# A change to a kernel

A Trainium2 kernel in Tile for eight cores. Each change is traced through the code before it is run; then its result is given, and at the end why.

## The inputs

From the reference program:

~~~python
kernel_name = 'mk_sandwich_d1_jaxref_r8_cbb9bd'
_drawn_inputs = setup_float32
def setup_float32(seed: int=0):
    np.random.seed(seed)
    _w = jnp.asarray
    def _L0_attn_setup():
        import jax, jax.numpy as jnp
        import numpy as np
        B, S, E, H = (2, 256, 512, 32)
        D = E // H
        ROPE_BASE = 10000.0
        MASK_VAL = -66504.0
        def _rope(x, cos, sin):
            x1, x2 = jnp.split(x, 2, axis=-1)
            return jnp.concatenate([x1 * cos - x2 * sin, x2 * cos + x1 * sin], axis=-1)
        key = jax.random.key(0)
        k1, k2, k3, k4, k5 = jax.random.split(key, 5)
        return {'hidden_states': jax.random.normal(k1, (B, S, E), dtype=jnp.float32), 'qkv_w': jax.random.normal(k2, (E, 3 * E), dtype=jnp.float32) * 0.02, 'qkv_b': jax.random.normal(k3, (3 * E,), dtype=jnp.float32) * 0.02, 'out_w': jax.random.normal(k4, (E, E), dtype=jnp.float32) * 0.02, 'out_b': jax.random.normal(k5, (E,), dtype=jnp.float32) * 0.02}
    _L0_attn_in = _L0_attn_setup()
    def _L0_ffn_setup():
        import jax, jax.numpy as jnp
        import numpy as np
        H = 512
        I = 256
        E = 16
        TOPK = 4
        SI = 256
        key = jax.random.key(0)
        ks = jax.random.split(key, 9)
        s = 0.02
        return {'hidden_states': jax.random.normal(ks[0], (2, 256, H), dtype=jnp.float32), 'gate_w': jax.random.normal(ks[1], (E, H), dtype=jnp.float32) * s, 'bias': jnp.zeros((E,), dtype=jnp.float32), 'Wg': jax.random.normal(ks[2], (E, I, H), dtype=jnp.float32) * s, 'Wu': jax.random.normal(ks[3], (E, I, H), dtype=jnp.float32) * s, 'Wd': jax.random.normal(ks[4], (E, H, I), dtype=jnp.float32) * s, 'Sg': jax.random.normal(ks[5], (SI, H), dtype=jnp.float32) * s, 'Su': jax.random.normal(ks[6], (SI, H), dtype=jnp.float32) * s, 'Sd': jax.random.normal(ks[7], (H, SI), dtype=jnp.float32) * s}
    _L0_ffn_in = _L0_ffn_setup()
    _d = {'L0_attn_hidden_states': _L0_attn_in['hidden_states'], 'L0_attn_qkv_w': _L0_attn_in['qkv_w'], 'L0_attn_qkv_b': _L0_attn_in['qkv_b'], 'L0_attn_out_w': _L0_attn_in['out_w'], 'L0_attn_out_b': _L0_attn_in['out_b'], 'L0_ffn_gate_w': _L0_ffn_in['gate_w'], 'L0_ffn_bias': _L0_ffn_in['bias'], 'L0_ffn_Wg': _L0_ffn_in['Wg'], 'L0_ffn_Wu': _L0_ffn_in['Wu'], 'L0_ffn_Wd': _L0_ffn_in['Wd'], 'L0_ffn_Sg': _L0_ffn_in['Sg'], 'L0_ffn_Su': _L0_ffn_in['Su'], 'L0_ffn_Sd': _L0_ffn_in['Sd']}
    _x0 = _d['L0_attn_hidden_states']
    _d['L0_attn_hidden_states'] = jax.random.normal(jax.random.fold_in(jax.random.key(0), 1), (2, 512, 512), dtype=_x0.dtype)
    del _x0
    return _d
def setup_float32(seed=0):
    import zlib
    import numpy as np
    out = dict(_drawn_inputs(seed))
    spreads = {'L0_ffn_bias': (0.0, 0.1)}
    factors = {}
    for name, (base, spread) in spreads.items():
        noise = np.random.default_rng([zlib.crc32(name.encode()), seed]).standard_normal(out[name].shape)
        drawn = base * np.exp(spread * noise) if base else spread * noise
        out[name] = jnp.asarray(drawn.astype(out[name].dtype))
    for name, factor in factors.items():
        out[name] = (out[name] * factor).astype(out[name].dtype)
    return out
def setup_inputs():
    return {k: jnp.asarray(v).astype(jnp.bfloat16) for k, v in setup_float32(0).items()}
~~~

## The kernel

This version passes the check below. Lines that stand in the diff are not repeated here, as marked.

~~~python
import numpy as np
import ml_dtypes
from concourse import mybir
import concourse.bass as bass
AF = mybir.ActivationFunctionType
ALU = mybir.AluOpType
AX = mybir.AxisListType
BF = mybir.dt.bfloat16
F32 = mybir.dt.float32
ALL = ("core_a", "core_b", "hbm")
GROUPS = [list(range(8))]
def input_shard_spec():
    return {
        "L0_ffn_Wg": (ALL, None, None),
        "L0_ffn_Wu": (ALL, None, None),
        "L0_ffn_Wd": (ALL, None, None),
    }
def _consts():
    bf = ml_dtypes.bfloat16
    ident = np.eye(128, dtype=np.float32)
    p = np.arange(128)
    mask = np.where(p[None, :] > p[:, None], -66504.0, 0.0)
    row0 = np.zeros((128, 128))
    row0[0, :] = 1.0
    keep = (p[None, :] >= p[:, None]).astype(np.float32)
    ind = (p[:, None] // 32 == np.arange(4)[None, :]).astype(np.float32)
    d = p % 32
    mats = []
    for hb in range(2):
        head = 4 * hb + p // 32
        spread = ((p[:, None] == (16 * head + d)[None, :]) & (d < 16)[None, :]).astype(np.float32)
        src = np.where(d < 8, 16 * head + d + 8, 16 * head + d - 8)
        turn = ((p[:, None] == src[None, :]) & (d < 16)[None, :]) * np.where(d < 8, -1.0, 1.0)[None, :]
        mats += [spread, turn]
    cb = np.concatenate([ident, mask, row0, keep] + mats + [ind], axis=1).astype(bf)
    half = 8
    inv = (1.0 / np.float32(10000.0) ** (np.arange(half, dtype=np.float32) / np.float32(half))).astype(np.float32)
    ang = np.arange(512, dtype=np.float32)[:, None] * inv[None, :]
    cos, sin = np.cos(ang).T, np.sin(ang).T
    tab = np.zeros((128, 1025), dtype=np.float32)
    tab[:, 0:512] = 0.5 * cos[p % 8]
    tab[:, 512:1024] = 0.5 * sin[p % 8]
    tab[:, 1024] = np.where(p % 32 == 16, -1.0, 0.0)
    return cb, tab.astype(np.float32)
def kernel(tc, ins, outs):
    nc = tc.nc
    V, A, P, T = nc.vector, nc.scalar, nc.gpsimd, nc.tensor
    x = ins["L0_attn_hidden_states"]
    Wqkv, bqkv = ins["L0_attn_qkv_w"], ins["L0_attn_qkv_b"]
    Wo, bo = ins["L0_attn_out_w"], ins["L0_attn_out_b"]
    gate_w, gbias = ins["L0_ffn_gate_w"], ins["L0_ffn_bias"]
    Wg, Wu, Wd = ins["L0_ffn_Wg"], ins["L0_ffn_Wu"], ins["L0_ffn_Wd"]
    Sg, Su, Sd = ins["L0_ffn_Sg"], ins["L0_ffn_Su"], ins["L0_ffn_Sd"]
    out = outs[0]
    cb_np, tab_np = _consts()
    cb_d = nc.inline_tensor(cb_np, name="cbf")
    tab_d = nc.inline_tensor(tab_np, name="tabf")
    pid_s = nc.sync.partition_id()
    b4 = nc.sync.snap((pid_s // 4) * 4)
    own = nc.sync.snap(pid_s)
    hg = nc.sync.snap((pid_s % 4) * 128)
    with tc.sbuf_pool(name="w", bufs=1) as wp, tc.sbuf_pool(name="k", bufs=1) as kp, \
            tc.sbuf_pool(name="d", bufs=2) as dp, tc.psum_pool(name="big", bufs=2) as big, \
            tc.psum_pool(name="sm", bufs=1) as sm:
        def bigt():
            return big.tile([128, 2, 512], F32, name="bigt")
        def smt(shape=(128, 512), dt=F32, tag="att"):
            return sm.tile(list(shape), dt, name="ps_" + tag, tag=tag, bufs=2 if tag == "att" else 1)
        cb = wp.tile([128, 1028], BF, name="cb")
        tab = wp.tile([128, 1025], F32, name="tab")
        xx = wp.tile([128, 8, 512], BF, name="xx")
        xb, xn = xx[:, 0:4, :], xx[:, 4:8, :]
        wq = wp.tile([128, 4, 3, 128], BF, name="wq")
        bq = wp.tile([1, 3, 128], BF, name="bq")
        wgu = wp.tile([128, 2, 2, 2, 512], BF, name="wgu")
        wgn, wun = wgu[:, 0], wgu[:, 1]
        wdn = wp.tile([128, 2, 4, 256], BF, name="wdn")
        wo = wp.tile([128, 4, 512], BF, name="wo")
        bo_s = wp.tile([128, 512], BF, name="bo_s")
        xo = wp.tile([64, 2, 512], BF, name="xo")
        gw = wp.tile([16, 512], BF, name="gw")
        gb = wp.tile([64, 16], BF, name="gb")
        sdn = wp.tile([128, 4, 256], BF, name="sdn")
        nc.scalar.dma_start(out=cb[:], in_=cb_d[:])
        nc.scalar.dma_start(out=tab[:], in_=tab_d[:])
        xr = x.rearrange("b (q p) e -> p (b q) e", p=128)
        for q in range(4):
            nc.sync.dma_start(out=xb[:, q, :], in_=xr[:, bass.ds(b4 + q, 1), :])
        wr = Wqkv.rearrange("(k p) (s c) -> p k s c", p=128, s=3)
        br = bqkv.rearrange("(o s c) -> o s c", o=1, s=3)
        for s in range(3):
            nc.sync.dma_start(out=wq[:, :, s, :], in_=wr[:, :, s, bass.ds(hg, 128)])
        nc.sync.dma_start(out=bq[:], in_=br[:, :, bass.ds(hg, 128)])
        for e in range(2):
            nc.sync.dma_start(out=wgn[:, e], in_=Wg[e].rearrange("(i p) h -> p i h", p=128))
            nc.sync.dma_start(out=wun[:, e], in_=Wu[e].rearrange("(i p) h -> p i h", p=128))
            nc.sync.dma_start(out=wdn[:, e], in_=Wd[e].rearrange("(k p) i -> p k i", p=128))
        V.memset(bo_s[:], 0.0)
        nc.sync.dma_start(out=wo[:], in_=Wo.rearrange("(k p) n -> p k n", p=128))
        nc.sync.dma_start(out=bo_s[0:1, :], in_=bo.rearrange("(o c) -> o c", o=1))
        xor = x.rearrange("b (h s j) e -> b j h s e", h=2, s=8)
        for b in range(2):
            for h in range(2):
                nc.sync.dma_start(out=xo[32 * b:32 * b + 32, h, :], in_=xor[b, :, h, bass.ds(own, 1), :])
        nc.sync.dma_start(out=gw[:], in_=gate_w[:, :])
        nc.sync.dma_start(out=gb[:], in_=gbias[:].partition_broadcast(64))
        nc.sync.dma_start(out=sdn[:], in_=Sd.rearrange("(k p) i -> p k i", p=128))
        ident, mask, row0, keep = (cb[:, 128 * i:128 * i + 128] for i in range(4))
        spread = (cb[:, 512:640], cb[:, 768:896])
        turn = (cb[:, 640:768], cb[:, 896:1024])
        ind = cb[:, 1024:1028]
        ones = wp.tile([1, 128], BF, name="ones")
        V.memset(ones[:], 1.0)
        mh = wp.tile([128, 1], F32, name="mh")
        V.memset(mh[:], -0.5)
        warm = wp.tile([128, 512], BF, name="warm", tag="cwb0")
        V.memset(warm[:], 0.0)
        wps = smt(tag="tok")
        for _ in range(24):
            T.matmul(wps[:], lhsT=warm[:, 0:128], rhs=warm[:], start=True, stop=True)
        def ln_stats(src, name):
            p = src.shape[0]
            st = kp.tile([p, 6], F32, name=name + "_st")
            mv = kp.tile([p, 2], F32, name=name + "_mv")
            rs = kp.tile([p, 1], F32, name=name + "_rs")
            ve = kp.tile([p, 1], F32, name=name + "_ve")
            V.bn_stats(out=st[:], in_=src)
            V.bn_aggr(out=mv[:], in_=st[:])
            V.tensor_scalar(out=ve[:], in0=mv[:, 1:2], scalar1=1e-5, scalar2=None, op0=ALU.add)
            P.tensor_tensor(out=rs[:], in0=ve[:], in1=mh[:p, :], op=ALU.pow)
            return mv, rs
        xnT = wp.tile([128, 4, 512], BF, name="xnT", tag="r2")
        stats = [ln_stats(xb[:, q, :], f"ln1_{q}") for q in range(4)]
        for q in range(4):
            mv, rs = stats[q]
            V.tensor_scalar(out=xn[:, q, :], in0=xb[:, q, :], scalar1=mv[:, 0:1], scalar2=rs[:, 0:1],
                            op0=ALU.subtract, op1=ALU.mult)
            tp = smt((128, 4, 128), BF)
            for e in range(4):
                T.transpose(tp[:, e, :], xn[:, q, 128 * e:128 * e + 128], ident)
            A.copy(out=xnT[:, :, 128 * q:128 * q + 128], in_=tp[:])
        bc = wp.tile([128, 2], F32, name="bc")
        bps = smt((128, 130), tag="tok")
        for s in range(2):
            T.matmul(bps[:, s:s + 1], lhsT=bq[:, s, :], rhs=ones[:, 0:1], start=True, stop=True)
        T.matmul(bps[:, 2:130], lhsT=ones[:], rhs=bq[:, 2, :], start=True, stop=True)
        V.tensor_copy(out=bc[:], in_=bps[:, 0:2])
        bvb = wp.tile([128, 128], F32, name="bvb")
        V.tensor_copy(out=bvb[:], in_=bps[:, 2:130])
        gwT = wp.tile([128, 4, 16], BF, name="gwT")
        sgT = wp.tile([128, 2, 4, 128], BF, name="sgT")
        suT = wp.tile([128, 2, 4, 128], BF, name="suT")
        sdT = wp.tile([128, 2, 512], BF, name="sdT")
        cnt = [0]
        def tr4(dst, srcs, tag="att"):
            tp = smt((128, 4, 128), BF, tag=tag)
            for k in range(4):
                T.transpose(tp[:, k, :], srcs[k], ident)
            eng = V.tensor_copy if cnt[0] % 2 else A.copy
            cnt[0] += 1
            eng(out=dst, in_=tp[:])
        def prep_gate():
            tp = smt((128, 4, 16), BF, tag="att")
# ... lines 164 to 179 stand in the diff
            e, nm, ib = units[n]
            src = {"g": wgn, "u": wun, "d": wdn}[nm]
            if e == 0:
                m = xb[:, ib, :] if nm == "d" else wp.tile([128, 512], BF, name=f"m{nm}{ib}")[:]
            elif nm == "d":
                m = wdn[:, 0].rearrange("p k c -> p (k c)")[:, 512 * ib:512 * ib + 512]
            else:
                m = src[:, 0, ib, :]
            if nm == "d":
                srcs = [src[:, e, k, 128 * ib:128 * ib + 128] for k in range(4)]
            else:
                srcs = [src[:, e, ib, 128 * k:128 * k + 128] for k in range(4)]
            tr4(m.rearrange("p (k c) -> p k c", c=128), srcs, tag="f" if n % 2 else "tok")
            mine[units[n]] = m
        every = [wp.tile([128, 8, 512], BF, name="all%d%s%d" % u) for u in units]
        fin = wp.tile([128, 8, 512], BF, name="fin")
        crs = [wp.tile([128, 8, 32], BF, name=f"cr{h}") for h in range(2)]
        WA = {u: t_ for u, t_ in zip(units, every)}
        def gather_unit(n):
            inc = main.remote_dma_broadcast_einops(every[n][:], mine[units[n]], remote_sem=main.sems[n], local_sem=main.sems[14],
                                                   repeat="R p c -> S p R c")
            main.wait_inc(main.sems[n], inc, acquire=[every[n][:]])
        def send(hf):
            inc = main.remote_dma_broadcast_einops(crs[hf][:], cT[hf][:], remote_sem=main.sems[12 + hf], rearrange="R p S c -> S p R c")
            main.wait_inc(main.sems[12 + hf], inc, acquire=[crs[hf][:]])
            return crs[hf]
        def all_left():
            main.wait_inc(main.sems[14], 12 * nc.gpsimd.remote_dma_broadcast_local_sem_inc,
                          acquire_for_writing=[mine[u] for u in units], block_collective=True)
        for n in range(6):
            prep_unit(n)
        with tc.collective(replica_groups=GROUPS, shared_outs=[t_[:] for t_ in every + crs + [fin]], sems=17, stream="m") as main:
            for n in range(5):
                gather_unit(n)
        qS = wp.tile([128, 2, 512], BF, name="qS")
        kF = wp.tile([128, 2, 512], BF, name="kF")
        vE = wp.tile([128, 4, 8, 17], BF, name="vE")
        V.memset(vE[:], 1.0)
        ab = wp.tile([128, 2, 2], F32, name="ab")
        for s in (1, 0):
            ps = smt()
            for k in range(4):
                T.matmul(ps[:], lhsT=wq[:, k, s, :], rhs=xnT[:, k, :], start=(k == 0), stop=(k == 3))
            pc = dp.tile([128, 2, 512], BF, name="pc", tag="pc")
            for c in range(2):
                V.scalar_tensor_tensor(out=pc[:, c, :], in0=ps[:], scalar=bc[:, s:s + 1], in1=tab[:, 512 * c:512 * c + 512],
                                       op0=ALU.add, op1=ALU.mult)
            rp = bigt()
            for hb in range(2):
                T.matmul(rp[:, hb, :], lhsT=spread[hb], rhs=pc[:, 0, :], start=True, stop=False)
                T.matmul(rp[:, hb, :], lhsT=turn[hb], rhs=pc[:, 1, :], start=False, stop=True)
                if s == 0:
                    A.copy(out=qS[:, hb, :], in_=rp[:, hb, :])
                else:
                    A.activation(out=kF[:, hb, :], in_=rp[:, hb, :], func=AF.Identity, bias=tab[:, 1024:1025], scale=1.0)
        for t in range(4):
            ps = smt()
            for k in range(4):
# ... lines 238 to 289 stand in the diff
            V.memset(mx[:], 0.0)
            for i in range(4):
                n = 128 * (i + 1)
                for pr in range(4):
                    hb, r0 = pr // 2, 64 * (pr % 2)
                    ps = bigt()
                    for u in range(2):
                        r = r0 + 32 * u
                        T.matmul(ps[:, u, 0:n], lhsT=qS[r:r + 32, hb, 128 * i:128 * i + 128], rhs=kF[r:r + 32, hb, 0:n],
                                 start=True, stop=False)
                    for u in range(2):
                        T.matmul(ps[:, u, 128 * i:n], lhsT=ident, rhs=mask, start=False, stop=True)
                    c0 = 64 * pr + 16
                    V.tensor_reduce(out=mx[:, i, c0:c0 + 33:32], in_=ps[:, :, 0:n], axis=AX.X, op=ALU.max)
            pm = bigt()
            for hb in range(2):
                for i in range(4):
# ... lines 307 to 351 stand in the diff
            V.tensor_tensor(out=sc[:], in0=sg[:], in1=gb[:], op=ALU.add)
            m8 = dp.tile([64, 8], F32, name="m8")
            V.max(out=m8[:], in_=sc[:])
            sm4 = dp.tile([64, 1], F32, name="sm4")
            V.reduce_sum(out=sm4[:], in_=m8[:, 0:4], axis=AX.X)
            V.tensor_scalar(out=sm4[:], in0=sm4[:], scalar1=1e-20, scalar2=None, op0=ALU.add)
            ri = dp.tile([64, 1], F32, name="ri")
            V.reciprocal(out=ri[:], in_=sm4[:])
            m4 = dp.tile([64, 8], F32, name="m4")
            V.tensor_copy(out=m4[:, 0:4], in_=m8[:, 0:4])
            V.tensor_copy(out=m4[:, 4:8], in_=m8[:, 0:1].to_broadcast([64, 4]))
            rp = dp.tile([64, 16], F32, name="rp")
            V.match_replace(out=rp[:], in_to_replace=m4[:], in_values=sc[:], imm_value=1e30)
            pk = dp.tile([64, 16], F32, name="pk")
            V.tensor_scalar(out=pk[:], in0=rp[:], scalar1=1e29, scalar2=ri[:, 0:1], op0=ALU.is_ge, op1=ALU.mult)
            cw = dp.tile([64, 16], BF, name="cw")
# ... lines 368 to 373 stand in the diff
            for q in range(2):
                ps = smt((128, 8, 64), tag="tok")
                for e in range(8):
# ... lines 377 to 440 stand in the diff
                V.tensor_reduce(out=ab[:, s, hb:hb + 1], in_=t_[:, hb, :], axis=AX.X, op=ALU.max, apply_absolute_value=True)
        pb = wp.tile([128, 2], BF, name="pb")
        V.tensor_tensor(out=pb[:], in0=ab[:, 0, :], in1=ab[:, 1, :], op=ALU.mult)
        bnd = smt((1, 8), tag="tok")
        for hb in range(2):
            T.matmul(bnd[:, 4 * hb:4 * hb + 4], lhsT=pb[:, hb:hb + 1], rhs=ind, start=True, stop=True)
        okh = wp.tile([1, 8], F32, name="okh")
        V.tensor_scalar(out=okh[:], in0=bnd[:], scalar1=60.0, scalar2=None, op0=ALU.is_le)
        oki = wp.tile([1, 1], mybir.dt.int32, name="oki")
        V.tensor_reduce(out=oki[:], in_=okh[:], axis=AX.X, op=ALU.min)
        ok = nc.values_load(oki[:, 0:1], engines=(mybir.EngineType.PE, mybir.EngineType.Activation, mybir.EngineType.DVE),
                            min_val=0, max_val=1)
# ... lines 453 to 471 stand in the diff
~~~

## The check

Each version is built for the chip and then run in the instruction-level simulator with its race detector on. The run must end, and the outputs must be finite and agree with the reference within bounds. A version can fail by a data race, a semaphore race, a deadlock, NaN or inf, wrong values, a read of memory that it has not written, or a refusal by the build. The simulator fills memory that was never written with NaN and refuses most reads of bytes that still belong to an earlier tile. Tile gives a tile its slot at its first write; tiles of one tag take their slots in the order in which the code first writes them, while other ready work may be reordered; a deadlock over slots is found when the kernel is built. The race detector takes semaphore waits and drains, with what follows from them, as order. Queue order serves between TensorE's matmuls and transposes, except in the row-tile case below; on another engine it does not order a compute instruction's write after an earlier compute instruction's read, whatever the distance. It also counts as data races, when nothing orders them, two engines on one PSUM bank and 32-partition quadrant, reads included; two matmuls from different row tiles of one tiling mode into one bank and quadrant; and two Pool instructions in which different Q7 cores both read or both write the same 16 partitions, the cores being counted from each operand's start partition. A wait on an engine's compute instruction covers its earlier compute instructions. Most reads of SBUF or PSUM bytes last written under another tensor's name are refused, padding included.

## Change 1, to the kernel above

~~~diff
--- before.py
+++ after.py
@@ -164,16 +164,20 @@
             for k in range(4):
                 T.transpose(tp[:, k, :], gw[:, 128 * k:128 * k + 128], ident[0:16, 0:16])
             V.tensor_copy(out=gwT[:], in_=tp[:])
-        def prep_rest():
+        def load_rest():
             sgu = wp.tile([128, 2, 2, 512], BF, name="sgu", tag="r2")
             sgn, sun = sgu[:, 0], sgu[:, 1]
             nc.sync.dma_start(out=sgn, in_=Sg.rearrange("(i p) h -> p i h", p=128))
             nc.sync.dma_start(out=sun, in_=Su.rearrange("(i p) h -> p i h", p=128))
+            return sgn, sun
+        def prep_rest(sgn, sun):
             for (n, t_) in ((sgn, sgT), (sun, suT)):
                 for ib in range(2):
-                    tr4(t_[:, ib, :, :], [n[:, ib, 128 * k:128 * k + 128] for k in range(4)])
+                    tr4(t_[:, ib, :, :], [n[:, ib, 128 * k:128 * k + 128] for k in range(4)], tag="f")
+                    yield
             for ib in range(2):
-                tr4(sdT[:, ib, :].rearrange("p (k c) -> p k c", c=128), [sdn[:, k, 128 * ib:128 * ib + 128] for k in range(4)])
+                tr4(sdT[:, ib, :].rearrange("p (k c) -> p k c", c=128), [sdn[:, k, 128 * ib:128 * ib + 128] for k in range(4)], tag="f")
+                yield
         units = [(e, nm, ib) for e in range(2) for nm in "gud" for ib in range(2)]
         mine = {}
         def prep_unit(n):
@@ -238,52 +242,61 @@
                 T.matmul(ps[:, 0:128], lhsT=xnT[:, k, 128 * t:128 * t + 128], rhs=wq[:, k, 2, :], start=(k == 0), stop=(k == 3))
             V.tensor_tensor(out=vE[:, t, :, 0:16], in0=ps[:, 0:128].rearrange("p (h c) -> p h c", c=16),
                             in1=bvb[:].rearrange("p (h c) -> p h c", c=16), op=ALU.add)
-        def attention(hf, unit=12):
-            cx = dp.tile([128, 2, 8, 16], BF, name=f"cx{hf}", bufs=1)
-            for pr in range(4):
-                for n in range(unit + 2 * pr, min(unit + 2 * pr + 2, 12)):
-                    prep_unit(n)
-                hb, r0 = pr // 2, 64 * (pr % 2)
-                q1 = 256 * hf + 256
-                tiles = [[(2 * hf, 0, 256 * hf), (2 * hf + 1, 256, 256 * hf + 128)]]
-                if hf:
-                    tiles.insert(0, [(0, 0, 256), (1, 256, 256)])
-                pts = {}
-                for ti, blocks in enumerate(tiles):
-                    w = blocks[-1][1] + q1 - blocks[-1][2]
-                    ps = bigt()
-                    for j, c, q0 in blocks:
-                        for u in range(2):
-                            r = r0 + 32 * u
-                            T.matmul(ps[:, u, c:c + q1 - q0], lhsT=kF[r:r + 32, hb, 128 * j:128 * j + 128],
-                                     rhs=qS[r:r + 32, hb, q0:q1], start=True, stop=True)
-                    diag = blocks[0][0] == 2 * hf
-                    pt = dp.tile([128, 2, 512], BF, name="ptd" if diag else "pto")
-                    A.activation(out=pt[:, :, 0:w], in_=ps[:, :, 0:w], func=AF.Exp)
-                    for j, c, q0 in blocks:
-                        pts[j] = (pt, c, q0)
-                    if diag:
-                        for u in range(2):
-                            dg = pt[:, u, :].rearrange("p (a c) -> p a c", c=256)[:, :, 0:128]
-                            V.scalar_tensor_tensor(out=dg, in0=dg, scalar=3e38,
-                                                   in1=keep.unsqueeze(1).to_broadcast([128, 2, 128]), op0=ALU.min, op1=ALU.mult)
-                pv = smt((128, 2, 2, 17))
-                for u in range(2):
-                    for i in range(2):
-                        nj = 2 * hf + i + 1
-                        for j in range(nj):
-                            pt, c, q0 = pts[j]
-                            c += 256 * hf + 128 * i - q0
-                            T.matmul(pv[:, i, u, :], lhsT=pt[:, u, c:c + 128], rhs=vE[:, j, 2 * pr + u, :],
-                                     start=(j == 0), stop=(j == nj - 1))
-                rc = dp.tile([128, 2, 2], F32, name="rc")
-                V.reciprocal(out=rc[:], in_=pv[:, :, :, 16])
-                V.tensor_tensor(out=cx[:, :, 2 * pr:2 * pr + 2, :], in0=pv[:, :, :, 0:16],
-                                in1=rc[:].unsqueeze(3).to_broadcast([128, 2, 2, 16]), op=ALU.mult)
+        def scores(hf, pr):
+            hb, r0 = pr // 2, 64 * (pr % 2)
+            q1 = 256 * hf + 256
+            tiles = [[(2 * hf, 0, 256 * hf), (2 * hf + 1, 256, 256 * hf + 128)]]
+            if hf:
+                tiles.insert(0, [(0, 0, 256), (1, 256, 256)])
+            pts = {}
+            for ti, blocks in enumerate(tiles):
+                w = blocks[-1][1] + q1 - blocks[-1][2]
+                ps = bigt()
+                for j, c, q0 in blocks:
+                    for u in range(2):
+                        r = r0 + 32 * u
+                        T.matmul(ps[:, u, c:c + q1 - q0], lhsT=kF[r:r + 32, hb, 128 * j:128 * j + 128],
+                                 rhs=qS[r:r + 32, hb, q0:q1], start=True, stop=True)
+                pt = dp.tile([128, 2, 512], BF, name="ptd" if blocks[0][0] == 2 * hf else "pto")
+                A.activation(out=pt[:, :, 0:w], in_=ps[:, :, 0:w], func=AF.Exp)
+                for j, c, q0 in blocks:
+                    pts[j] = (pt, c, q0)
+            return pts
+        def weigh(hf, pr, pts, cx):
+            pt = pts[2 * hf][0]
+            for u in range(2):
+                dg = pt[:, u, :].rearrange("p (a c) -> p a c", c=256)[:, :, 0:128]
+                V.scalar_tensor_tensor(out=dg, in0=dg, scalar=3e38,
+                                       in1=keep.unsqueeze(1).to_broadcast([128, 2, 128]), op0=ALU.min, op1=ALU.mult)
+            pv = smt((128, 2, 2, 17))
+            for u in range(2):
+                for i in range(2):
+                    nj = 2 * hf + i + 1
+                    for j in range(nj):
+                        pt, c, q0 = pts[j]
+                        c += 256 * hf + 128 * i - q0
+                        T.matmul(pv[:, i, u, :], lhsT=pt[:, u, c:c + 128], rhs=vE[:, j, 2 * pr + u, :],
+                                 start=(j == 0), stop=(j == nj - 1))
+            return pv
+        def normalize(hf, pr, pv, cx):
+            rc = dp.tile([128, 2, 2], F32, name="rc")
+            V.reciprocal(out=rc[:], in_=pv[:, :, :, 16])
+            V.tensor_tensor(out=cx[:, :, 2 * pr:2 * pr + 2, :], in0=pv[:, :, :, 0:16],
+                            in1=rc[:].unsqueeze(3).to_broadcast([128, 2, 2, 16]), op=ALU.mult)
+        def context(hf):
+            return dp.tile([128, 2, 8, 16], BF, name=f"cx{hf}", bufs=1)
+        def turn_context(hf, cx):
             cps = smt((128, 2, 128), BF)
             for i in range(2):
                 T.transpose(cps[:, i, :], cx[:, i, :, :].rearrange("p h c -> p (h c)"), ident)
             V.tensor_copy(out=cT[hf][:], in_=cps[:].rearrange("p i (s c) -> p (i s) c", c=32))
+        def attention(hf, unit=12):
+            cx = context(hf)
+            for pr in range(4):
+                for n in range(unit + 2 * pr, min(unit + 2 * pr + 2, 12)):
+                    prep_unit(n)
+                normalize(hf, pr, weigh(hf, pr, scores(hf, pr), cx), cx)
+            turn_context(hf, cx)
         cT = [wp.tile([128, 8, 32], BF, name=f"cT{h}") for h in range(2)]
         def subtract_max():
             mx = wp.tile([128, 4, 256], BF, name="mx", tag="wq")
@@ -307,45 +320,54 @@
                     T.matmul(pm[:, hb, 128 * i:128 * i + 128], lhsT=mx[:, i, 128 * hb:128 * hb + 128], rhs=ident,
                              start=True, stop=True)
             V.tensor_tensor(out=qS[:], in0=pm[:], in1=qS[:], op=ALU.add)
-        def tokens(hf, cr):
+        def tokens(hf, cr, res):
             cg = dp.tile([128, 4, 2, 32], BF, name="cg")
             V.tensor_copy(out=cg[:].rearrange("p k b c -> p b k c"), in_=cr[:].rearrange("p (b k) c -> p b k c", b=2))
             y = smt((64, 512), tag="tok")
             T.matmul(y[:], lhsT=row0[:, 0:64], rhs=bo_s[:], start=True, stop=False)
             for k in range(4):
                 T.matmul(y[:], lhsT=cg[:, k, :, :].rearrange("p b c -> p (b c)"), rhs=wo[:, k, :], start=False, stop=(k == 3))
+            yield
             mv, rs = ln_stats(y[:], f"lna{hf}")
+            yield
             xs = kp.tile([64, 512], F32, name="xs", bufs=2)
             V.scalar_tensor_tensor(out=xs[:], in0=y[:], scalar=rs[:, 0:1], in1=xo[:, hf, :], op0=ALU.mult, op1=ALU.add)
             mv2, rs2 = ln_stats(xs[:], f"lnb{hf}")
+            yield
             hh = dp.tile([64, 512], BF, name="hh", tag="hh")
             V.tensor_scalar(out=hh[:], in0=xs[:], scalar1=mv2[:, 0:1], scalar2=rs2[:, 0:1], op0=ALU.subtract, op1=ALU.mult)
             hp = smt((128, 4, 64), BF, tag="tok")
             for k in range(4):
                 T.transpose(hp[:, k, :], hh[:, 128 * k:128 * k + 128], ident[0:64, 0:64])
+            yield
             hT = kp.tile([128, 4, 64], BF, name=f"hT{hf}")
             V.tensor_copy(out=hT[:], in_=hp[:])
+            res["hT"] = hT
             nb = dp.tile([64, 2], F32, name="nb")
             V.scalar_tensor_tensor(out=nb[:, 0:1], in0=mv2[:, 0:1], scalar=-1.0, in1=rs2[:], op0=ALU.mult, op1=ALU.mult)
             V.scalar_tensor_tensor(out=nb[:, 1:2], in0=mv[:, 0:1], scalar=-1.0, in1=rs[:], op0=ALU.mult, op1=ALU.mult)
             h2 = dp.tile([64, 512], F32, name="h2", tag="pc")
             A.activation(out=h2[:], in_=xs[:], func=AF.Identity, scale=rs2[:, 0:1], bias=nb[:, 0:1])
+            yield
             hl = dp.tile([64, 512], BF, name="hl", bufs=1)
             V.tensor_tensor(out=hl[:], in0=h2[:], in1=hh[:], op=ALU.subtract)
+            lp = smt((128, 4, 64), BF, tag="tok")
+            for k in range(4):
+                T.transpose(lp[:, k, :], hl[:, 128 * k:128 * k + 128], ident[0:64, 0:64])
+            yield
+            lT = dp.tile([128, 4, 64], BF, name="lT")
+            A.copy(out=lT[:], in_=lp[:])
+            lg = smt((64, 16), tag="tok")
+            for k in range(4):
+                T.matmul(lg[:], lhsT=hT[:, k, :], rhs=gwT[:, k, :], start=(k == 0), stop=False)
+            for k in range(4):
+                T.matmul(lg[:], lhsT=lT[:, k, :], rhs=gwT[:, k, :], start=False, stop=(k == 3))
             x1 = kp.tile([64, 512], F32, name=f"x1_{hf}")
             A.activation(out=x1[:], in_=xs[:], func=AF.Identity, bias=nb[:, 1:2], scale=1.0)
-            lp = smt((128, 4, 64), BF, tag="tok")
-            for k in range(4):
-                T.transpose(lp[:, k, :], hl[:, 128 * k:128 * k + 128], ident[0:64, 0:64])
-            lT = dp.tile([128, 4, 64], BF, name="lT", bufs=1)
-            A.copy(out=lT[:], in_=lp[:])
-            lg = smt((64, 16), tag="tok")
-            for k in range(4):
-                T.matmul(lg[:], lhsT=hT[:, k, :], rhs=gwT[:, k, :], start=(k == 0), stop=False)
-            for k in range(4):
-                T.matmul(lg[:], lhsT=lT[:, k, :], rhs=gwT[:, k, :], start=False, stop=(k == 3))
+            res["x1"] = x1
             th = dp.tile([64, 16], F32, name="th")
             A.activation(out=th[:], in_=lg[:], func=AF.Tanh, scale=0.5)
+            yield
             sg = dp.tile([64, 16], F32, name="sg")
             V.tensor_scalar(out=sg[:], in0=th[:], scalar1=0.5, scalar2=0.5, op0=ALU.mult, op1=ALU.add)
             sc = dp.tile([64, 16], F32, name="sc")
@@ -368,6 +390,7 @@
             V.tensor_tensor(out=cw[:], in0=pk[:], in1=sc[:], op=ALU.mult)
             cp = smt((16, 64), BF, tag="tok")
             T.transpose(cp[:], cw[:], ident[0:64, 0:64])
+            yield
             cwT = dp.tile([16, 64], BF, name="cwT")
             V.tensor_copy(out=cwT[:], in_=cp[:])
             cwb = wp.tile([128, 8, 2, 64], BF, name=f"cwb{hf}", tag=f"cwb{hf}")
@@ -377,64 +400,79 @@
                     ex = 8 * q + e
                     T.matmul(ps[:, e, :], lhsT=cb[0:16, ex:ex + 1].to_broadcast([16, 128]), rhs=cwT[:], start=True, stop=True)
                 (A.copy if q else V.tensor_copy)(out=cwb[:, 4 * q:4 * q + 4].rearrange("p r a c -> p (r a) c"), in_=ps[:])
-            return x1, hT, cwb
-        def moe(hf, hT, cwb):
-            f = smt((128, 4, 64), tag="f")
-            for a in range(2):
-                for g in range(2):
-                    ps = bigt()
-                    for gu in range(2):
-                        for e in range(4):
-                            for ib in range(2):
-                                w_ = WA[a, "gu"[gu], ib]
-                                c = 128 * e + 64 * ib
-                                for k in range(4):
-                                    T.matmul(ps[:, gu, c:c + 64], lhsT=w_[:, 4 * g + e, 128 * k:128 * k + 128], rhs=hT[:, k, :],
-                                             start=(k == 0), stop=(k == 3))
-                    sl = dp.tile([128, 512], BF, name="slb")
-                    A.activation(out=sl[:], in_=ps[:, 0, :], func=AF.Silu)
-                    t = dp.tile([128, 512], BF, name="tb")
-                    V.tensor_tensor(out=t[:], in0=ps[:, 1, :], in1=sl[:], op=ALU.mult)
-                    z = dp.tile([128, 4, 2, 64], BF, name="z")
-                    V.tensor_tensor(out=z[:], in0=t[:].rearrange("p (e i c) -> p e i c", e=4, i=2),
-                                    in1=cwb[:, 4 * g:4 * g + 4, a, :].unsqueeze(2).to_broadcast([128, 4, 2, 64]), op=ALU.mult)
+            res["cwb"] = cwb
+        class Half:
+            def __init__(self, hf):
+                self.hf, self.z, self.first, self.res = hf, {}, True, {}
+            def down(self, n, w, z, last=False):
+                for ib in range(2):
+                    for hb in range(4):
+                        T.matmul(self.f[:, hb, :], lhsT=w(ib, hb), rhs=z[:, ib, :], start=self.first,
+                                 stop=(last and ib == 1 and hb == 3))
+                        self.first = False
+            def gu(self, a, g):
+                hT = self.res["hT"]
+                ps = bigt()
+                for gu in range(2):
                     for e in range(4):
                         for ib in range(2):
-                            for hb in range(4):
-                                T.matmul(f[:, hb, :], lhsT=WA[a, "d", ib][:, 4 * g + e, 128 * hb:128 * hb + 128], rhs=z[:, e, ib, :],
-                                         start=(a + g + e + ib + hb == 0), stop=(a == 1 and g == 1 and e == 3 and ib == 1 and hb == 3))
-                if a == 0:
-                    ps = bigt()
-                    for gu, wT in ((0, sgT), (1, suT)):
-                        for ib in range(2):
+                            w_ = WA[a, "gu"[gu], ib]
+                            c = 128 * e + 64 * ib
                             for k in range(4):
-                                T.matmul(ps[:, gu, 64 * ib:64 * ib + 64], lhsT=wT[:, ib, k, :], rhs=hT[:, k, :],
+                                T.matmul(ps[:, gu, c:c + 64], lhsT=w_[:, 4 * g + e, 128 * k:128 * k + 128], rhs=hT[:, k, :],
                                          start=(k == 0), stop=(k == 3))
-                    sls = dp.tile([128, 128], F32, name="sls", bufs=1)
-                    A.activation(out=sls[:], in_=ps[:, 0, 0:128], func=AF.Silu)
-                    zs = kp.tile([128, 2, 64], BF, name=f"zs{hf}")
-                    V.tensor_tensor(out=zs[:].rearrange("p i c -> p (i c)"), in0=ps[:, 1, 0:128], in1=sls[:], op=ALU.mult)
-                    for hb in range(4):
-                        for ib in range(2):
-                            T.matmul(f[:, hb, :], lhsT=sdT[:, ib, 128 * hb:128 * hb + 128], rhs=zs[:, ib, :], start=False, stop=False)
-            return f
-        def final(hf, f, x1):
-            fT = dp.tile([128, 4, 64], BF, name="fT")
-            A.copy(out=fT[:], in_=f[:])
-            fs = smt((64, 512), BF, tag="f")
-            for hb in range(4):
-                T.transpose(fs[:, 128 * hb:128 * hb + 128], fT[:, hb, :], ident)
-            mv, rs = ln_stats(fs[:], f"lnc{hf}")
-            ft = dp.tile([64, 512], F32, name="ft", tag="pc")
-            V.tensor_scalar(out=ft[:], in0=fs[:], scalar1=mv[:, 0:1], scalar2=rs[:, 0:1], op0=ALU.subtract, op1=ALU.mult)
-            x2 = dp.tile([64, 512], BF, name="x2", tag="hh")
-            V.tensor_tensor(out=x2[:], in0=ft[:], in1=x1[:], op=ALU.add)
-            part = fin[64 * hf:64 * hf + 64]
-            inc = main.remote_dma_broadcast_einops(part, x2[:], remote_sem=main.sems[15 + hf], repeat="R p c -> S p R c")
-            main.wait_inc(main.sems[15 + hf], inc, acquire=[part])
-            o = out.rearrange("b (h r j) e -> b h j r e", h=2, r=8)
-            for b in range(2):
-                (nc.sync if b else nc.scalar).dma_start(out=o[b, hf], in_=part[32 * b:32 * b + 32, :, :])
+                sl = dp.tile([128, 512], BF, name="slb")
+                A.activation(out=sl[:], in_=ps[:, 0, :], func=AF.Silu)
+                t = dp.tile([128, 512], BF, name="tb")
+                V.tensor_tensor(out=t[:], in0=ps[:, 1, :], in1=sl[:], op=ALU.mult)
+                self.t = t
+                self.t_of = (a, g)
+            def weight(self):
+                a, g = self.t_of
+                z = dp.tile([128, 4, 2, 64], BF, name="z", bufs=4)
+                V.tensor_tensor(out=z[:], in0=self.t[:].rearrange("p (e i c) -> p e i c", e=4, i=2),
+                                in1=self.res["cwb"][:, 4 * g:4 * g + 4, a, :].unsqueeze(2).to_broadcast([128, 4, 2, 64]), op=ALU.mult)
+                self.z[a, g] = z
+            def dn(self, a, g, last=False):
+                if self.first:
+                    self.f = smt((128, 4, 64), tag="att" if self.hf else "f")
+                for e in range(4):
+                    self.down(e, lambda ib, hb: WA[a, "d", ib][:, 4 * g + e, 128 * hb:128 * hb + 128], self.z[a, g][:, e],
+                              last and e == 3)
+            def shared(self):
+                hT = self.res["hT"]
+                ps = bigt()
+                for gu, wT in ((0, sgT), (1, suT)):
+                    for ib in range(2):
+                        for k in range(4):
+                            T.matmul(ps[:, gu, 64 * ib:64 * ib + 64], lhsT=wT[:, ib, k, :], rhs=hT[:, k, :],
+                                     start=(k == 0), stop=(k == 3))
+                sls = dp.tile([128, 128], F32, name="sls", bufs=1)
+                A.activation(out=sls[:], in_=ps[:, 0, 0:128], func=AF.Silu)
+                self.zs = kp.tile([128, 2, 64], BF, name=f"zs{self.hf}")
+                V.tensor_tensor(out=self.zs[:].rearrange("p i c -> p (i c)"), in0=ps[:, 1, 0:128], in1=sls[:], op=ALU.mult)
+            def shared_dn(self):
+                self.down(0, lambda ib, hb: sdT[:, ib, 128 * hb:128 * hb + 128], self.zs)
+            def final(self):
+                hf = self.hf
+                fT = dp.tile([128, 4, 64], BF, name="fT")
+                A.copy(out=fT[:], in_=self.f[:])
+                fs = smt((64, 512), BF, tag="tok")
+                for hb in range(4):
+                    T.transpose(fs[:, 128 * hb:128 * hb + 128], fT[:, hb, :], ident)
+                yield
+                mv, rs = ln_stats(fs[:], f"lnc{hf}")
+                yield
+                ft = dp.tile([64, 512], F32, name="ft", tag="pc")
+                V.tensor_scalar(out=ft[:], in0=fs[:], scalar1=mv[:, 0:1], scalar2=rs[:, 0:1], op0=ALU.subtract, op1=ALU.mult)
+                x2 = dp.tile([64, 512], BF, name="x2", tag="hh")
+                V.tensor_tensor(out=x2[:], in0=ft[:], in1=self.res["x1"][:], op=ALU.add)
+                part = fin[64 * hf:64 * hf + 64]
+                inc = main.remote_dma_broadcast_einops(part, x2[:], remote_sem=main.sems[15 + hf], repeat="R p c -> S p R c")
+                main.wait_inc(main.sems[15 + hf], inc, acquire=[part])
+                o = out.rearrange("b (h r j) e -> b h j r e", h=2, r=8)
+                for b in range(2):
+                    (nc.sync if b else nc.scalar).dma_start(out=o[b, hf], in_=part[32 * b:32 * b + 32, :, :])
         attention(0, 6)
         for s, t_ in ((1, kF), (0, qS)):
             for hb in range(2):
@@ -453,19 +491,92 @@
         with tc.If(ok == 0):
             subtract_max()
             attention(0)
-        prep_gate()
-        cr0 = send(0)
-        for n in range(5, 8):
-            gather_unit(n)
-        t0 = tokens(0, cr0)
-        attention(1)
-        prep_rest()
-        cr1 = send(1)
-        for n in range(8, 12):
-            gather_unit(n)
-        t1 = tokens(1, cr1)
-        all_left()
-        f0 = moe(0, t0[1], t0[2])
-        final(0, f0, t0[0])
-        f1 = moe(1, t1[1], t1[2])
-        final(1, f1, t1[0])
+        rest = load_rest()
+        ET = mybir.EngineType
+        with tc.manual_schedule(engines={ET.PE, ET.Activation, ET.DVE, ET.Pool}):
+            step = lambda it: next(it, None)
+            h0, h1 = Half(0), Half(1)
+            cx = context(1)
+            pr = prep_rest(*rest)
+            prep_gate()
+            t0 = tokens(0, send(0), h0.res)
+            for n in range(5, 8):
+                gather_unit(n)
+            s0 = scores(1, 0)
+            s1 = scores(1, 1)
+            step(t0)
+            p = weigh(1, 0, s0, cx)
+            step(t0)
+            normalize(1, 0, p, cx)
+            s2 = scores(1, 2)
+            p = weigh(1, 1, s1, cx)
+            step(pr)
+            step(t0)
+            normalize(1, 1, p, cx)
+            s3 = scores(1, 3)
+            p = weigh(1, 2, s2, cx)
+            step(pr)
+            step(t0)
+            normalize(1, 2, p, cx)
+            p = weigh(1, 3, s3, cx)
+            step(t0)
+            normalize(1, 3, p, cx)
+            step(t0)
+            turn_context(1, cx)
+            t1 = tokens(1, send(1), h1.res)
+            for n in range(8, 12):
+                gather_unit(n)
+            h0.gu(0, 0)
+            step(t0)
+            step(pr)
+            step(t0)
+            step(t1)
+            step(t0)
+            h0.weight()
+            h0.gu(0, 1)
+            step(t1)
+            h0.dn(0, 0)
+            step(pr)
+            step(pr)
+            step(t1)
+            h0.weight()
+            step(pr)
+            h0.gu(1, 0)
+            step(t1)
+            h0.dn(0, 1)
+            h0.weight()
+            h0.gu(1, 1)
+            step(t1)
+            h0.weight()
+            step(t1)
+            h1.gu(0, 0)
+            step(t1)
+            step(t1)
+            step(t1)
+            h1.weight()
+            h1.gu(0, 1)
+            h1.weight()
+            h0.shared()
+            h1.dn(0, 0)
+            h0.shared_dn()
+            h1.dn(0, 1)
+            h0.dn(1, 0)
+            h0.dn(1, 1, last=True)
+            f0 = h0.final()
+            step(f0)
+            h1.gu(1, 0)
+            step(f0)
+            h1.shared()
+            h1.weight()
+            step(f0)
+            h1.gu(1, 1)
+            h1.shared_dn()
+            h1.dn(1, 0)
+            h1.weight()
+            h1.dn(1, 1, last=True)
+            f1 = h1.final()
+            for _ in f1:
+                pass
+            all_left()
+            for it in (t0, t1, f0, f1, pr):
+                assert next(it, "end") == "end"
~~~

### Trace

1. The hunks in order.
   - `prep_rest` splits into `load_rest` (the `sgu` tile, tag `r2`, two loads) and a generator. Its six `tr4` calls move from PSUM tag `att` to tag `f`, with a `yield` after each.
   - `attention` splits into `scores`, `weigh`, `normalize`, `context` and `turn_context`, on tags `big` and `att` and tiles `ptd`, `pto`, `rc` and `cx`.
   - `tokens` becomes a generator with eight `yield`s. `lT` loses `bufs=1`, `x1` moves below `lg`, and results go to `res`.
   - `moe` and `final` become class `Half`. Accumulator `f` uses tag `f` for half 0 and `att` for half 1, `fs` moves to `tok`, and `z` gets `bufs=4`.
   - The tail is rewritten inside `tc.manual_schedule` over PE, Activation, DVE and Pool, with explicit interleaving.

2. `load_rest`: does `sgu` overlay a live tile? Tag `r2` is also the tag of `xnT`, in `wp` with `bufs=1`. The last printed read of `xnT` is the v matmul `lhsT=xnT[:, k, 128 * t:...]`, which stands before the first `attention(0, 6)`. `load_rest()` comes after that and after the `If`, so the release of `xnT` depends on nothing later. This closes.

3. `scores` and `weigh`: do slots of `big` (2) and of `ptd`/`pto` (2 each, `dp` default) run out?
   - `s0` and `s1` each take two `bigt` tiles, four writes into two slots. Each is freed by its own `Exp`, which follows at once in code, so the PE waits only on earlier ACT work.
   - `ptd` and `pto` hold pairs 0 and 1. `s2` needs the pair 0 tiles freed, and `p = weigh(1, 0, s0, cx)` stands before `s2`. `s3` likewise follows `weigh(1, 1, ...)`.
   - The masking in place on `pt` is on DVE, between the `Exp` and the `pv` matmuls, as before.

   No cycle forms here.

4. Tag `att`, two slots: the writers in order are the `prep_gate` tile, `pv` for pairs 0 to 3, `cps`, and later `h1.f`. Each `pv` is read by its `normalize` before the second `pv` after it is written. `cps` is copied inside `turn_context`. `h1.f` then holds one slot with no later `att` writer. This one is sound.

5. Segments of `tokens`, counted by `yield`:
   - 1: `y` (tok).
   - 2: `ln_stats(y)`.
   - 3: `xs`, which reads `y`, and its statistics.
   - 4: `hh`, `hp` (tok).
   - 5: `hT` copy, `nb`, `h2`.
   - 6: `hl`, `lp` (tok).
   - 7: `lT`, `lg` (tok), `x1`, `th`.
   - 8: the routing, `cp` (tok).
   - 9: `cwT` copy, then two `ps = smt((128, 8, 64), tag="tok")`, then `res["cwb"]`.

   In the tail, `step(t0)` occurs six times before `turn_context(1, cx)`: segments 1 to 6. After `h0.gu(0, 0)` come `step(t0)` (7), `step(pr)`, `step(t0)` (8), `step(t1)` (half 1, segment 1) and `step(t0)` (9). `h0.weight()` follows 9, so `res["cwb"]` exists when Python reads it.

6. Tag `tok` has one slot, by `bufs=2 if tag == "att" else 1`. Does the order `cp`(0), `y`(1), `ps`(0) fit it?
   - `y`(1) waits for `cp`(0) to be released. Its reader is `V.tensor_copy(out=cwT[:], in_=cp[:])` in segment 9 of half 0. On DVE only `cg`(1) stands between, and that waits on `send(1)`. The PE can wait there and go on.
   - `ps`(0), q = 0, is written after `y`(1), so it needs `y`(1) released. The readers of `y`(1) are `ln_stats(y[:], ...)` in segment 2 and the `xs` instruction in segment 3 of half 1. The next `step(t1)` comes after `h0.weight()` and `h0.gu(0, 1)`.
   - On DVE, the copy of `ps`(0) into `cwb` for q = 0 is `V.tensor_copy`, and it stands before those readers. So the copy waits for the `ps` matmuls, the matmuls wait for the slot of `y`(1), and the slot waits for `ln_stats`, which is queued behind the copy.

   With DVE named in `manual_schedule`, the printed order is the queue order. The Trainium skill's PSUM page states that the VectorE queue is strict FIFO, so `ln_stats` cannot overtake the copy. The cycle closes: DVE copy, PE `ps`, slot `tok`, DVE `ln_stats`.

7. Could the slot be taken in another order? `y`(1) is first written at `T.matmul(y[:], lhsT=row0[:, 0:64], ...)` before the `ps` matmuls in code, and tiles of one tag are first written in code order. PE is also in the manual set. The question closes against the change.

8. Tag `f`, one slot: who holds it?
   - The generator `pr` has six segments: four for `sgT`/`suT` and two for `sdT`. `step(pr)` occurs twice during attention and once between segments 7 and 8 of `t0`. Then come `step(pr)`, `step(pr)` after `h0.dn(0, 0)`, and one more after the next `h0.weight()`. That is six in all.
   - `h0.dn(0, 0)` has `self.first` true, so it runs `self.f = smt((128, 4, 64), tag="att" if self.hf else "f")` with hf = 0, hence tag `f`. Its 32 matmuls write that tile.
   - `h0.f` stays in use through `dn(0, 1)`, `shared_dn`, `dn(1, 0)` and `dn(1, 1, last=True)`. Its only reader is `A.copy(out=fT[:], in_=self.f[:])` in `h0.final()`.
   - The fourth `step(pr)` runs `tr4(..., tag="f")` for `suT`, ib = 1. Its `T.transpose(tp[:, k, :], ...)` needs the one slot of `f`, which `h0.f` holds.

   On PE the transposes stand before `h0.dn(0, 1)` and the rest. The transposes wait for `h0.f` to be released, which needs `A.copy` in `final`, which needs `dn(1, 1)`, which is behind the transposes on the same queue. This is a second cycle, independent of the first. Even free ordering could not open it: `h0.shared()` reads `suT` and `h0.shared_dn()` reads `sdT`, both filled through this tag, and `shared_dn` must precede the release.

9. Remaining places.
   - `z` with `bufs=4` is taken in code order h0(0,0), h0(0,1), h0(1,0), h0(1,1), h1(0,0), and so on. The fifth needs h0(0,0) released by `h0.dn(0, 0)`, which stands earlier. The sixth needs h0(0,1), released by `h0.dn(0, 1)`, also earlier. The seventh and eighth follow both `h0.dn(1, ...)`.
   - `fs` on `tok` comes after `t1` has finished its segments.
   - For `first`, the first `down` matmul has `start=True`, which clears the bits of the bank, and all later ones accumulate. By the skill's PSUM page the other columns' first writes then overwrite. The values would be right.
   - `all_left()` moves to the end, after the last `h1.final`; the readers of the gathered weights wait on their own `main.sems[n]`.

10. Ranking. The slot cycles on `f` (step 8) and on `tok` (step 6) hold on every schedule that keeps the printed order, and a deadlock over slots is found while the kernel is built, ahead of any race or value. No operand was found that an engine may not take. The expected result is a deadlock, on the single-slot PSUM tags `tok` and `f`.

Verdict before the run: it deadlocks (chance of passing: 4 in 100).

### Result

The version was refused by the build.

~~~text
ValueError: Not enough space for pool "d" with 28.8125 kb per partition, max_allocated=0 in MemoryType.SB. There was 27.125 kb per partition left
Pool allocated at kernel.py:77
~~~

## Trying a fix

The build refuses pool "d": 28.8125 kb wanted, 27.125 kb left. Recounted with small tiles padded to 32 bytes, the pool's tags sum to 29504 bytes, exactly 28.8125 kb. The kernel above needed 26944. `z` with `bufs=4` adds 2048 and `lT` without `bufs=1` adds 512. At least 1728 bytes must go. Four `z` tiles can be live before `h0.dn(1, 0)`, and `z` keeps its count here; `slb` can share `ptd`, whose last tiles are read in `weigh(1, 3, ...)`, before any `slb` is written. That frees 2048. Behind this stand the cycles of steps 6 and 8: `y` of half 1 holds `tok` before segment 9 of `t0`, and `h0.f` holds `f` before three `step(pr)`. Segment 9 and those steps have to come first.

~~~diff
--- before.py
+++ after.py
@@ -422,5 +422,5 @@
                                 T.matmul(ps[:, gu, c:c + 64], lhsT=w_[:, 4 * g + e, 128 * k:128 * k + 128], rhs=hT[:, k, :],
                                          start=(k == 0), stop=(k == 3))
-                sl = dp.tile([128, 512], BF, name="slb")
+                sl = dp.tile([128, 512], BF, name="slb", tag="ptd")
                 A.activation(out=sl[:], in_=ps[:, 0, :], func=AF.Silu)
                 t = dp.tile([128, 512], BF, name="tb")
@@ -531,15 +531,15 @@
             step(pr)
             step(t0)
-            step(t1)
-            step(t0)
+            step(t0)
+            step(t1)
             h0.weight()
             h0.gu(0, 1)
             step(t1)
-            h0.dn(0, 0)
             step(pr)
             step(pr)
+            step(pr)
+            h0.dn(0, 0)
             step(t1)
             h0.weight()
-            step(pr)
             h0.gu(1, 0)
             step(t1)
~~~

Pool "d" falls to 27456 bytes, 26.8125 kb, under 27.125. Each wait for a slot in the tail now points at an instruction earlier in code: `y` of half 1 follows the last `ps` of half 0, and `h0.f` follows all six `tr4` tiles. The generators keep their counts of nine and six segments. The risk is in left-out lines, in the manual order beside the collective, and in `all_left()` standing after the last sends; the count of space is exact. Chance of passing: 77 in 100.

The patched version passed the check.

The run confirms that the patched version builds and passes; it was not run on a chip. The patch cures the space fault by a real saving and keeps the new depths of `z` and `lT`. The reordered steps were not tested alone, so neither slot cycle is proven by a message. It gives up the early start of `y` of half 1 ahead of segment 9, and `suT` and `sdT` are filled before `h0.dn(0, 0)`. Giving `tb` the tag `pto` would save as much.

## Why change 1 failed

The deciding rule comes from the build's message: a pool must fit in what the pools opened before it left, whatever the order of its tiles in time. Every tag counts at its largest tile times its `bufs`, also when its tiles are dead in one phase. Before the change the `dp` tiles were protected only by 832 spare bytes, which the depth of 2 for `z` and `bufs=1` for `lT` kept free.

On a chip. The build refuses this version, so no program exists and nothing reaches a chip.

The trace in hindsight. No step added up SBUF. Step 1 noted "`lT` loses `bufs=1`" and "`z` gets `bufs=4`", and step 9 examined `z` only for slot order, taking the space for granted. The sum could be formed from the printed tiles: `w` and `k` come to about 180.7 KiB, and the Trainium skill's SBUF page gives about 208 KiB usable, leaving near 27 KiB for pool `d`.

Step 10 ranked the slot cycles first, but the refusal came at the pool's space. The cycle of step 8 is strong on the code: `h0.f` holds the one `f` slot while `tr4(..., tag="f")` must still fill `suT` and `sdT`, which `h0` needs before it frees `f`. Step 6's rests on `manual_schedule` keeping the printed order, which no message confirms. The patched version has neither, since it moves the steps concerned ahead of the tile that would hold the slot.

To carry over. When a change raises the `bufs` of a tag, drops a `bufs=1`, adds a tag or makes the largest tile of a tag larger, multiply out the added bytes and add up every pool against the usable SBUF per partition, beside tracing slot order.
